# A change to a kernel

A Trainium2 kernel in raw Bass. Each change is traced through the code before it is run; then its result is given, and at the end why.

## The inputs

The reference program's inputs, by name, type and shape:

~~~text
L0_attn_x: float32 [4, 256, 256]
L0_attn_q_kernel: float32 [16, 256, 128]
L0_attn_kv_kernel: float32 [2, 8, 256, 128]
L0_attn_out_kernel: float32 [16, 128, 256]
L0_attn_q_norm_scale: float32 [128]
L0_attn_k_norm_scale: float32 [128]
L0_ffn_w_gate: float32 [256, 1024]
L0_ffn_w_up: float32 [256, 1024]
L0_ffn_w_down: float32 [1024, 256]
L1_attn_W_K: float32 [16, 128, 256]
L1_attn_W_Q: float32 [16, 128, 256]
L1_attn_W_V: float32 [16, 128, 256]
L1_attn_W_O: float32 [256, 2048]
L1_ffn_W1: float32 [1024, 256]
L1_ffn_W2: float32 [256, 1024]
L1_ffn_W3: float32 [1024, 256]
~~~

## The kernel

This version passes the check below. Parts that the changes do not touch are left out, as marked.

~~~python
from contextlib import ExitStack
import concourse.bass as bass
from concourse import mybir
F32 = mybir.dt.float32
F32R = mybir.dt.float32r
BF16 = mybir.dt.bfloat16
ALU = mybir.AluOpType
ACT = mybir.ActivationFunctionType
AX_X = mybir.AxisListType.X
P = 128
D = 256
NC = D // P
TOK = 1024
TILES = TOK // P
DH = 128
PAIRS = 8
UNITS = 8 * PAIRS
HID = 1024
LN_EPS = 1e-5
RMS_EPS = 1e-6
ATTN_SCALE = 0.08838834764831845
ROPE_BASE = 10000.0
LOW = -3.0e38
MASKED = -1.0e30
WA = (1024, 1536)
WA_FFN = 2048
WB = 512
WB_FFN = 1024
FIRST_SLOT, LOOP_FROM, LOOP_STEP, LOOPS, LAST_SLOT = -5, 11, 16, 3, 70
FIRST_TAIL = UNITS - 8 + 7
HI_HI, HI_LO, LO_HI = (0, 0), (0, 1), (1, 0)
PASSES = (HI_HI, HI_LO, LO_HI)
def live(it, c):
    return it is not None or 0 <= c < UNITS
def need(eng, sem, it, c, per=1):
    if it is not None:
        eng.wait_ge(sem, it * (LOOP_STEP * per) + max(c, 1))
    elif c > 0:
        eng.wait_ge(sem, c)
# ... lines 40 to 44 left out
def build(nc, x_in, wa, wax, wb, wdown0, w2t, consts, scales, out):
    with ExitStack() as ctx:
        def sb(name, shape, dt=F32):
            return ctx.enter_context(nc.sbuf_tensor(name, shape, dt))
        def sem(name):
            return ctx.enter_context(nc.semaphore(name))
        bank = [ctx.enter_context(nc.psum_tensor(f"bank{i}", [P, 512], F32)) for i in range(8)]
        S_BANK, PJ_BANK, TQ_BANK, PT_BANK, O_BANK, OP_BANK = 0, 2, 4, 5, 6, 7
# ... lines 53 to 57 left out
        a_w = [[sb(f"a_{part}{s}", [P, WA_FFN], F32R) for part in ("hi", "lo")] for s in range(2)]
        b_w = [[sb(f"b_{part}{s}", [P, WB_FFN], F32R) for part in ("hi", "lo")] for s in range(2)]
# ... lines 60 to 62 left out
        scores = sb("scores", [P, 2, 384])
# ... lines 64 to 83 left out
        had_r = sb("had_r", [P, P], F32R)
# ... lines 85 to 90 left out
        gate = sb("gate", [P, 2, 512])
        hid = qk[:, :, :].rearrange("p (b h) t -> p b (h t)", b=2).rearrange("p b (j t) -> p b j t", j=4)
        mag = v[:, 0, :, :].rearrange("p t d -> p (t d)").rearrange("p (j t) -> p j t", j=4)
        cmp = sb("cmp", [P, 6, 512], BF16)
        cnt = sb("cnt", [P, 4, 512], BF16)
        encf = [e[:, :, :].rearrange("p h t -> p (h t)").rearrange("p (j t) -> p j t", j=4) for e in enc]
        w2_a = sb("w2_a", [P, 8, D])
        w2_b = v[:, 1, :, :]
        w2_s = [sb("w2_hi", [P, 512], F32R), sb("w2_lo", [P, 512], F32R)]
        s_x = [sem(f"x_loaded{i}") for i in range(4)]
        s_ident, s_rope, s_mask = sem("identity_loaded"), sem("rotation_loaded"), sem("masks_loaded")
        s_scl, s_w2 = sem("scales_loaded"), sem("w2_loaded")
        s_zero, s_half, s_tab, s_scq, s_hadr = (sem(n) for n in ("zero_set", "half_set", "tables_made", "qscale_made", "had_copied"))
        ln = {n: sem("ln_" + n) for n in ("stats", "mv", "ve", "r", "xn", "turned", "hi", "lo")}
# ... lines 105 to 107 left out
        at = [{n: sem(f"L{L}_{n}") for n in names} for L in range(2)]
# ... lines 109 to 111 left out
        ff = [{n: sem(f"F{f}_{n}") for n in fnames} for f in range(2)]
        s_bf, s_w2hi, s_w2lo, s_hadmm, s_hadev = (sem(n) for n in ("butterfly", "w2_hi_made", "w2_lo_made", "had_product", "w2_made"))
# ... lines 114 to 131 left out
        def ln_pool(pool, st, t):
            i = 8 * st + t
            pool.wait_ge(ln["ve"], i + 1)
            nc.gpsimd.tensor_tensor(ln_r[:, t:t + 1], ln_ve[:, t:t + 1], neg_half[:, 0:1], ALU.pow).then_inc(ln["r"], 1)
        def ln_dve_scale(dve, st, t):
            i = 8 * st + t
            dve.wait_ge(ln["r"], i + 1)
            if i >= 4:
                dve.wait_ge(ln["turned"], i - 3)
            nc.vector.tensor_scalar(xn[:, t % 4, :], x[:, t, :], ln_mv[:, t, 0:1], ln_r[:, t:t + 1],
                                    ALU.subtract, ALU.mult).then_inc(ln["xn"], 1)
        def ln_pe(pe, st, t, bk):
            i = 8 * st + t
            pe.wait_ge(ln["xn"], i + 1)
            for c in range(NC):
                mm = pe.transpose(bank[bk][:, c * P:(c + 1) * P], xn[:, t % 4, c * P:(c + 1) * P], ident)
            mm.then_inc(ln["turned"], 1)
        def ln_act(act, st, t, bk):
            i = 8 * st + t
            act.wait_ge(ln["turned"], i + 1)
            src = bank[bk][:, 0:D].rearrange("p (c t) -> p c t", c=NC)
            nc.scalar.copy(xT[0][:, :, t * P:(t + 1) * P], src).then_inc(ln["hi"], 1)
        def ln_dve_lo(dve, st, t, bk):
            i = 8 * st + t
            dve.wait_ge(ln["hi"], i + 1)
            src = bank[bk][:, 0:D].rearrange("p (c t) -> p c t", c=NC)
            nc.vector.tensor_tensor(xT[1][:, :, t * P:(t + 1) * P], src, xT[0][:, :, t * P:(t + 1) * P].bitcast(F32),
                                    ALU.subtract).then_inc(ln["lo"], 1)
        def pe_slot(pe, L, it, c):
# ... lines 161 to 211 left out
            if L == 1:
                m = c + 5
                if live(it, m):
                    t, slot = m % 8, (m // 8) % 2
                    if it is None and m < 8:
                        pe.wait_ge(ln["lo"], 16 + m + 1)
                    need(pe, s["vev"], it, m)
                    for i, (g, (l, r)) in enumerate([(g, p) for g in range(NC) for p in PASSES]):
                        mm = pe.matmul(bank[TQ_BANK][:, 0:D], xT[l][:, g, t * P:(t + 1) * P],
# ... lines 221 to 249 left out
        def act_slot(act, L, it, c):
# ... lines 251 to 264 left out
            if live(it, m):
# ... lines 266 to 272 left out
                else:
                    half, w = t // 4, t % 4
                    need(act, s["scores"], it, m - t + 4 * half - 4)
                    nc.scalar.copy(qk[:, w, half * 512:(half + 1) * 512], bank[PJ_BANK + m % 2][:, :]).then_inc(s["qkev"], 1)
            if L == 0:
                m = c + 2
                if live(it, m):
# ... lines 280 to 284 left out
            if live(it, c):
# ... lines 286 to 289 left out
                for r, (c0, c1) in enumerate(((0, 128), (128, 384))):
                    scale = rms_r[:, 2 * b + r, hh:hh + 1] if L == 0 else float(DH) ** -0.5
                    nc.scalar.activation(probs[:, c % 4, c0:c1], scores[:, c % 2, c0:c1], ACT.Exp,
                                         bias=negmax[:, c % 2, r:r + 1], scale=scale,
                                         accum_out=rowsum[:, c % 4, r:r + 1]).then_inc(s["exp"], 1)
        def dve_slot(dve, L, it, c):
            s = at[L]
            m = c - 1
            if live(it, m):
                need(dve, s["exp"], it, 2 * m + 2, 2)
                nc.vector.reciprocal(rinv[:, m % 4, :], rowsum[:, m % 4, :]).then_inc(s["rinv"], 1)
                need(dve, s["rinv"], it, m + 1)
                for r, (c0, c1) in enumerate(((0, 128), (128, 384))):
                    nc.vector.tensor_scalar(probs[:, m % 4, c0:c1], probs[:, m % 4, c0:c1], rinv[:, m % 4, r:r + 1], None,
                                            ALU.mult).then_inc(s["pnorm"], 1)
            m = c - 7
            if live(it, m):
                t = m % 8
                need(dve, s["op"], it, m + 1)
                nc.vector.tensor_tensor(x[:, t, :], bank[OP_BANK][:, 0:D], x[:, t, :], ALU.add).then_inc(s["opadd"], 1)
            if live(it, c):
                u = c % 8
                b, hh = u // 2, u % 2
                need(dve, s["scores"], it, c + 1)
                need(dve, s["exp"], it, 2 * c - 2, 2)
            m = c - 4
            if live(it, m):
                w = m % 8
                need(dve, s["ehi"], it, m + 1)
                dst = slice((w // 2) * D, (w // 2 + 1) * D)
                nc.vector.tensor_tensor(enc[1][:, w % 2, dst], bank[O_BANK][:, 0:D], enc[0][:, w % 2, dst].bitcast(F32),
                                        ALU.subtract).then_inc(s["elo"], 1)
            if live(it, c):
                for r, (c0, c1) in enumerate(((0, 128), (128, 384))):
                    nc.vector.tensor_tensor_reduce(out=scores[:, c % 2, c0:c1], in0=bank[S_BANK + c % 2][:, c0:c1],
                                                   in1=mask[L][:, c0:c1], scale=1.0, scalar=LOW, op0=ALU.add, op1=ALU.max,
                                                   accum_out=rowmax[:, c % 2, r:r + 1]).then_inc(s["max"], 1)
            if live(it, c):
                need(dve, s["max"], it, 2 * c + 2, 2)
                if L == 0:
                    need(dve, s["rp"], it, c - hh + 2)
# ... lines 331 to 333 left out
                else:
                    nc.vector.tensor_scalar(negmax[:, c % 2, :], rowmax[:, c % 2, :], -float(DH) ** -0.5, None,
                                            ALU.mult).then_inc(s["nb"], 1)
            m = c + 4
            if live(it, m):
                t = m % 8
                if L == 0:
# ... lines 341 to 361 left out
        def split(hi, lo, src, eng, s_hi, wait, s_lo):
            nc.gpsimd.tensor_tensor(hi, src, zero[:, 0:1].broadcast_to(list(src.shape)), ALU.add).then_inc(s_hi, 1)
            wait()
            nc.gpsimd.tensor_tensor(lo, src, hi.bitcast(F32), ALU.subtract).then_inc(s_lo, 1)
# ... lines 366 to 411 left out
        def slots(eng, L, body, head, tail):
            for c in range(FIRST_SLOT, LOOP_FROM):
                body(eng, L, None, c)
                if c < FIRST_SLOT + 4:
                    head(c - FIRST_SLOT + 4)
            with eng.Fori(0, LOOPS) as it:
                for j in range(LOOP_STEP):
                    body(eng, L, it, LOOP_FROM + j)
            for c in range(LOOP_FROM + LOOP_STEP * LOOPS, LAST_SLOT + 1):
                body(eng, L, None, c)
                tail(c - FIRST_TAIL)
        def pe_gate_up(pe, f, k):
            s, L = ff[f], at[f]
            th, t = k // 2, k % 2
            base = 16 * f + 8
            for j in range(4):
                i = 4 * k + j
                r = i % 3
                if j == 0:
# ... lines 431 to 437 left out
                    pe.wait_ge(s["h"], i - 2)
                elif i == 0:
                    pe.wait_ge(L["max"], 2 * UNITS)
                elif i == 1:
                    pe.wait_ge(L["rot" if f == 0 else "qkev"], UNITS)
                else:
                    pe.wait_ge(L["ptev"], UNITS)
                    pe.wait_ge(ln["lo"], base + 4)
                for up in range(2):
# ... lines 447 to 452 left out
                if k == 0:
                    for tile in ((4,), (5, 6), (7,), ())[j]:
# ... lines 455 to 458 left out
                        else:
                            pe.wait_ge(ln["lo"], base + tile - 1)
                        ln_pe(pe, 2 * f + 1, tile, 6 + tile % 2)
        def pe_down(pe, f, k):
            s, L = ff[f], at[f]
            t = k % 2
            for tt in range(4):
                d = 4 * k + tt
                if tt == 0:
                    pe.wait_ge(s["hi"], 4 * k + 4)
                    pe.wait_ge(s["lo"], 4 * k + 4)
                    if k < 2:
                        pe.wait_ge(s["w"], pieces_until(f, f"b{t}"))
                if d < 2:
                    pe.wait_ge(ln["lo"], 16 * f + 16)
                if f == 0 and tt == 0 and k == 2:
                    pe.wait_ge(s_hadev, 2)
                if d >= 2:
                    pe.wait_ge(s["xadd"], d - 1)
                for q, (j, (l, r)) in enumerate([(j, p) for j in range(4) for p in PASSES]):
                    mm = pe.matmul(bank[6 + d % 2][:, 0:D], encf[l][:, j, tt * P:(tt + 1) * P],
                                   b_w[t][r][:, j * D:(j + 1) * D], start=q == 0, stop=q == 11)
                mm.then_inc(s["down"], 1)
        def pe_hadamard(pe, q):
            pe.wait_ge(s_w2lo, q + 1)
            pe.wait_ge(ff[0]["xadd"], (4, 8, 12, 12)[q])
            if q:
                pe.wait_ge(s_hadev, q)
            for r in range(2):
                mm = pe.matmul(bank[6][:, :], had_r[:, :], w2_s[r][:, :], start=r == 0, stop=r == 1)
            mm.then_inc(s_hadmm, 1)
        def pe_ffn0(pe):
            pe_gate_up(pe, 0, 0)
            pe_gate_up(pe, 0, 1)
            pe_gate_up(pe, 0, 2)
            pe_down(pe, 0, 0)
            pe_gate_up(pe, 0, 3)
            pe.wait_ge(s_hadr, 1)
            pe_hadamard(pe, 0)
            pe.wait_ge(s_hadev, 1)
            pe_down(pe, 0, 1)
            pe_hadamard(pe, 1)
            pe_down(pe, 0, 2)
            for t in range(4):
                pe.wait_ge(ff[0]["xadd"], 12)
                pe.wait_ge(s_hadev, 2)
                pe.wait_ge(ln["lo"], 16 + max(t - 1, 0))
                ln_pe(pe, 2, t, 6 + t % 2)
            pe.wait_ge(ln["lo"], 20)
            pe_hadamard(pe, 2)
            pe_hadamard(pe, 3)
            pe.wait_ge(s_hadev, 4)
            pe_down(pe, 0, 3)
        def pe_ffn1(pe):
            pe_gate_up(pe, 1, 0)
            pe_gate_up(pe, 1, 1)
# ... lines 515 to 520 left out
        def act_silu(act, f, i):
            s = ff[f]
            act.wait_ge(s["gate"], i + 1)
            if i >= 2:
                act.wait_ge(s["h"], i - 1)
            nc.scalar.activation(gate[:, i % 2, :], bank[2 * (i % 3)][:, :], ACT.Silu).then_inc(s["silu"], 1)
        def act_ln_gate(act, f):
            st = 2 * f + 1
            ln_act(act, st, 4, 6)
            act_silu(act, f, 0)
            ln_act(act, st, 5, 7)
            ln_act(act, st, 6, 6)
            act_silu(act, f, 1)
            ln_act(act, st, 7, 7)
            act_silu(act, f, 2)
            act_silu(act, f, 3)
        def act_hi(act, f, k):
            s = ff[f]
            if k == 0:
                act.wait_ge(at[f]["op"], UNITS)
            else:
                act.wait_ge(s["down"], 4 * k)
            for j in range(4):
                act.wait_ge(s["hs" if f == 0 else "h"], 4 * k + j + 1)
                nc.scalar.copy(encf[0][:, j, :], hid[:, k % 2, j, :]).then_inc(s["hi"], 1)
        def act_hadamard(act, q):
            act.wait_ge(s_hadmm, q + 1)
            nc.scalar.mul(w2_a[:, 2 * q:2 * q + 2, :].rearrange("p a d -> p (a d)"), bank[6][:, :],
                          float(HID) ** -0.5).then_inc(s_hadev, 1)
        def act_ffn0(act):
            s = ff[0]
            act_ln_gate(act, 0)
            for k in range(4):
                if k:
                    for j in range(4):
                        act_silu(act, 0, 4 * k + j)
                if k == 0:
                    act.wait_ge(at[0]["pv"], UNITS)
                for j in range(4):
                    act.wait_ge(s["h"], 4 * k + j + 1)
                    if k:
                        act.wait_ge(s["cmp"], 6 * k)
                    nc.scalar.activation(mag[:, j, :], hid[:, k % 2, j, :], ACT.Abs).then_inc(s["abs"], 1)
                if k == 3:
                    act_hadamard(act, 0)
                if k:
                    act_hi(act, 0, k - 1)
            act_hadamard(act, 1)
            for t in range(4):
                ln_act(act, 2, t, 6 + t % 2)
            act_hadamard(act, 2)
            act_hadamard(act, 3)
            act_hi(act, 0, 3)
        def act_ffn1(act):
            act_ln_gate(act, 1)
# ... lines 576 to 583 left out
        def dve_hidden(dve, f, i):
            s = ff[f]
            k, j = i // 4, i % 4
            dve.wait_ge(s["silu"], i + 1)
            dve.wait_ge(s["up"], i + 1)
            if i == 0:
                dve.wait_ge(at[f]["scores"], UNITS)
            if k >= 2:
                dve.wait_ge(s["hi"], 4 * k - 4)
                dve.wait_ge(s["lo"], 4 * k - 4)
            nc.vector.tensor_tensor(hid[:, k % 2, j, :], bank[2 * (i % 3) + 1][:, :], gate[:, i % 2, :],
                                    ALU.mult).then_inc(s["h"], 1)
        def dve_ln_hidden(dve, f):
            st = 2 * f + 1
            ln_dve_scale(dve, st, 7)
            ln_dve_lo(dve, st, 4, 6)
            dve_hidden(dve, f, 0)
            ln_dve_lo(dve, st, 5, 7)
            ln_dve_lo(dve, st, 6, 6)
            dve_hidden(dve, f, 1)
            ln_dve_lo(dve, st, 7, 7)
            dve_hidden(dve, f, 2)
            dve_hidden(dve, f, 3)
        def dve_xadd(dve, f, k, tt):
            s = ff[f]
            d, t = 4 * k + tt, 4 * (k // 2) + tt
            dve.wait_ge(s["down"], d + 1)
            nc.vector.tensor_tensor(x[:, t, :], bank[6 + d % 2][:, 0:D], x[:, t, :], ALU.add).then_inc(s["xadd"], 1)
            if f == 0 and k % 2 == 1:
                dve.wait_ge(s["xadd"], d + 1)
                ln_dve_stats(dve, 2, t)
        def dve_compare(dve, k, n):
            s = ff[0]
            a, b = ((0, 1), (0, 2), (1, 2), (0, 3), (1, 3), (2, 3))[n]
            dve.wait_ge(s["abs"], 4 * k + b + 1)
            nc.vector.tensor_tensor(cmp[:, n, :], mag[:, a, :], mag[:, b, :], ALU.is_ge).then_inc(s["cmp"], 1)
        s_cnt = sem("kept_counts")
        def dve_keep(dve, k, between=()):
            s = ff[0]
            C01, C02, C12, C03, C13, C23 = range(6)
            rules = ((C01, C02, C03, ALU.add, ALU.is_ge, 1.5), (C12, C13, C01, ALU.subtract, ALU.is_ge, 0.5),
                     (C02, C12, C23, ALU.subtract, ALU.is_lt, 0.5), (C03, C13, C23, ALU.add, ALU.is_lt, 1.5))
            dve.wait_ge(s["cmp"], 6 * k + 6)
            for j, (a, b, _, _, _, _) in enumerate(rules):
                nc.vector.tensor_tensor(cnt[:, j, :], cmp[:, a, :], cmp[:, b, :], ALU.add).then_inc(s_cnt, 1)
            for j, (_, _, c, op, _, _) in enumerate(rules):
                dve.wait_ge(s_cnt, 8 * k + j + 1)
                nc.vector.tensor_tensor(cnt[:, j, :], cnt[:, j, :], cmp[:, c, :], op).then_inc(s_cnt, 1)
            for j, (_, _, _, _, keep, than) in enumerate(rules):
                dve.wait_ge(s_cnt, 8 * k + 4 + j + 1)
                h = hid[:, k % 2, j, :]
                nc.vector.scalar_tensor_tensor(out=h, in0=cnt[:, j, :], scalar=than, in1=h, op0=keep,
                                               op1=ALU.mult).then_inc(s["hs"], 1)
                if between and j % 2 == 1:
                    between[j // 2]()
        def dve_ffn0(dve):
            dve_ln_hidden(dve, 0)
            for k in range(4):
                if k:
                    for j in range(4):
                        dve_hidden(dve, 0, 4 * k + j)
                for n in range(6):
                    if k >= 2 and n in (0, 2, 3, 5):
                        dve_xadd(dve, 0, k - 2, (0, 2, 3, 5).index(n))
                    dve_compare(dve, k, n)
                if k < 3:
                    dve_keep(dve, k)
            for t in range(4):
                ln_dve_scale(dve, 2, t)
            def two(tt):
                dve_xadd(dve, 0, 2, tt)
                dve_xadd(dve, 0, 2, tt + 1)
            two(0)
            dve_keep(dve, 3, (lambda: two(2), lambda: None))
            for t in range(4):
                ln_dve_lo(dve, 2, t, 6 + t % 2)
            for tt in range(4):
                dve_xadd(dve, 0, 3, tt)
                if tt:
                    ln_dve_scale(dve, 2, 3 + tt)
            ln_dve_scale(dve, 2, 7)
        def dve_ffn1(dve):
            s = ff[1]
            dve_ln_hidden(dve, 1)
# ... lines 668 to 704 left out
        def pool_tail(pool, f):
            def tail(t):
                n = t + FIRST_TAIL - (LOOP_FROM + LOOP_STEP * LOOPS)
                if n < 5:
                    pool_piece(pool, f, n)
                if t >= 0:
                    ln_pool(pool, 2 * f + 1, t)
            return tail
        def pool_lo(pool, k):
            s = ff[0]
            for j in range(4):
                pool.wait_ge(s["hi"], 4 * k + j + 1)
                pool.wait_ge(s["down"], 4 * k) if k else pool.wait_ge(at[0]["op"], UNITS)
                nc.gpsimd.tensor_tensor(encf[1][:, j, :], hid[:, k % 2, j, :], encf[0][:, j, :].bitcast(F32),
                                        ALU.subtract).then_inc(s["lo"], 1)
# ... lines 720 to 768 left out
        def _(pool):
# ... lines 770 to 780 left out
                                            ALU.mult).then_inc(s_tab, 1)
            for t in range(4, TILES):
                ln_pool(pool, 0, t)
            slots(pool, 0, pool_slot, lambda t: None, pool_tail(pool, 0))
            for n in range(5, len(pieces[0])):
                pool_piece(pool, 0, n)
            pool.wait_ge(s_ident, 16)
            nc.gpsimd.tensor_tensor(had_r[:, :], cst[:, 128:256], zero[:, 0:1].broadcast_to([P, P]), ALU.add).then_inc(s_hadr, 1)
            pool_lo(pool, 0)
            pool.wait_ge(s_w2, 16)
            src, dst, n = w2_a[:, :, :], w2_b, 0
            for h in (4, 2, 1):
                a = src.rearrange("p (g s h) d -> p g s (h d)", s=2, h=h)
                b = dst.rearrange("p (g s h) d -> p g s (h d)", s=2, h=h)
                nc.gpsimd.tensor_tensor(b[:, :, 0, :], a[:, :, 0, :], a[:, :, 1, :], ALU.add).then_inc(s_bf, 1)
                nc.gpsimd.tensor_tensor(b[:, :, 1, :], a[:, :, 0, :], a[:, :, 1, :], ALU.subtract).then_inc(s_bf, 1)
                n += 2
                pool.wait_ge(s_bf, n)
                src, dst = dst, src
            def w2_part(q):
                if q:
                    pool.wait_ge(s_hadmm, q)
                split(w2_s[0][:, :], w2_s[1][:, :], src[:, 2 * q:2 * q + 2, :].rearrange("p a d -> p (a d)"), pool, s_w2hi,
                      lambda: pool.wait_ge(s_w2hi, q + 1), s_w2lo)
            w2_part(0)
            pool_lo(pool, 1)
            pool.wait_ge(raw_as[1][0], 16)
            pool.wait_ge(ff[0]["up"], 12)
            w = WA[1] // 4
            for part in range(4):
                cs = slice(part * w, (part + 1) * w)
                split(a_w[0][0][:, cs], a_w[0][1][:, cs], raw_a[:, 0, cs], pool, at[1]["a0hi"],
                      lambda: pool.wait_ge(at[1]["a0hi"], part + 1), at[1]["a0"])
            pool_lo(pool, 2)
            for t in range(4):
                ln_pool(pool, 2, t)
            w2_part(1)
            w2_part(2)
            w2_part(3)
            pool_lo(pool, 3)
            for t in range(4, 8):
                ln_pool(pool, 2, t)
            slots(pool, 1, pool_slot, lambda t: None, pool_tail(pool, 1))
            for n in range(5, len(pieces[1])):
                pool_piece(pool, 1, n)
        @block.scalar
        def _(act):
            act.dma_start(cst[:, 0:256], consts[:, 0:256]).then_inc(s_ident, 16)
            act.dma_start(raw_a[:, 0, 0:WA[0]], wa[0][0]).then_inc(raw_as[0][0], 16)
            act.dma_start(scl[:, :, :], scales).then_inc(s_scl, 16)
            act.dma_start(cst[:, 256:768], consts[:, 256:768]).then_inc(s_rope, 16)
            act.dma_start(cst[:, 768:1536], consts[:, 768:1536]).then_inc(s_mask, 16)
            act.wait_ge(raw_as[0][0], 16)
            nc.scalar.copy(a_w[0][0][:, 0:WA[0]], raw_a[:, 0, 0:WA[0]]).then_inc(at[0]["a0hi"], 1)
            for t in range(4):
                ln_act(act, 0, t, 4 + t)
            for L in range(2):
                def tail(t):
                    if 2 <= t < 6:
                        if t == 2:
                            act.wait_ge(at[L]["proj"], UNITS)
                            if L == 1:
                                act.wait_ge(at[L]["vproj"], UNITS)
                        ln_act(act, 2 * L + 1, t - 2, TQ_BANK)
                slots(act, L, act_slot, lambda t: ln_act(act, 2 * L, t, 6 + t % 2), tail)
                (act_ffn0, act_ffn1)[L](act)
        @block.vector
        def _(dve):
# ... lines 849 to 867 left out
            for L in range(2):
                def tail(t):
                    if 0 <= t:
                        dve.wait_ge(at[L]["opadd"], UNITS - 8 + t + 1)
                        ln_dve_stats(dve, 2 * L + 1, t)
                    if 1 <= t:
                        ln_dve_scale(dve, 2 * L + 1, t - 1)
                    if 2 <= t < 6:
                        ln_dve_lo(dve, 2 * L + 1, t - 2, TQ_BANK)
                slots(dve, L, dve_slot, lambda t: ln_dve_lo(dve, 2 * L, t, 6 + t % 2), tail)
                (dve_ffn0, dve_ffn1)[L](dve)
        @block.tensor
        def _(pe):
            pe.wait_ge(s_ident, 16)
            for t in range(4):
                ln_pe(pe, 0, t, 4 + t)
            for L in range(2):
                def head(t):
                    if L == 0:
                        pe.wait_ge(ln["lo"], t - 1)
                    else:
                        pe.wait_ge(ff[0]["xadd"], 16)
                        pe.wait_ge(ln["lo"], 16 + t - 1)
                    ln_pe(pe, 2 * L, t, 6 + t % 2)
                def tail(t):
                    if 1 <= t < 5:
                        if t == 1:
                            pe.wait_ge(at[L]["tqev" if L == 0 else "vev"], UNITS)
                        else:
                            pe.wait_ge(ln["lo"], 8 * (2 * L + 1) + t - 1)
                        ln_pe(pe, 2 * L + 1, t - 1, TQ_BANK)
                slots(pe, L, pe_slot, head, tail)
                (pe_ffn0, pe_ffn1)[L](pe)
def shape_constants(np):
    i = np.arange(P)
# ... lines 903 to 919 left out
def kernel(**inputs):
# ... lines 921 to 951 left out
    d = {n: nc.dram_tensor(f"in_{n}", v.shape, F32, kind="ExternalInput").ap() for n, v in arrays.items()}
    out = nc.dram_tensor("out", (TOK, D), F32, kind="ExternalOutput").ap()
# ... lines 954 to 958 left out
~~~

## The check

Each version is built for the chip and then run in the instruction-level simulator with its race detector on. The run must end, and the outputs must be finite and agree with the reference within bounds. A version can fail by a data race, a semaphore race, a deadlock, NaN or inf, wrong values, a read of memory that it has not written, or a refusal by the build. The simulator fills memory that was never written with NaN and refuses most reads of bytes that still belong to an earlier tile.

## Change 1, to the kernel above

~~~diff
--- before.py
+++ after.py
@@ -28,6 +28,7 @@
 WB_FFN = 1024
 FIRST_SLOT, LOOP_FROM, LOOP_STEP, LOOPS, LAST_SLOT = -5, 11, 16, 3, 70
 FIRST_TAIL = UNITS - 8 + 7
+HEAD_DOWN = -4
 HI_HI, HI_LO, LO_HI = (0, 0), (0, 1), (1, 0)
 PASSES = (HI_HI, HI_LO, LO_HI)
 def live(it, c):
@@ -91,11 +92,12 @@
         gate = sb("gate", [P, 2, 512])
         hid = qk[:, :, :].rearrange("p (b h) t -> p b (h t)", b=2).rearrange("p b (j t) -> p b j t", j=4)
         mag = v[:, 0, :, :].rearrange("p t d -> p (t d)").rearrange("p (j t) -> p j t", j=4)
-        cmp = sb("cmp", [P, 6, 512], BF16)
-        cnt = sb("cnt", [P, 4, 512], BF16)
+        work = sb("work", [P, 2560])
+        bits = work[:, :].bitcast(BF16).rearrange("p (n t) -> p n t", t=512)
+        cmp, cnt = bits[:, 0:6, :], bits[:, 6:10, :]
         encf = [e[:, :, :].rearrange("p h t -> p (h t)").rearrange("p (j t) -> p j t", j=4) for e in enc]
         w2_a = sb("w2_a", [P, 8, D])
-        w2_b = v[:, 1, :, :]
+        w2_b = work[:, 0:8 * D].rearrange("p (a d) -> p a d", d=D)
         w2_s = [sb("w2_hi", [P, 512], F32R), sb("w2_lo", [P, 512], F32R)]
         s_x = [sem(f"x_loaded{i}") for i in range(4)]
         s_ident, s_rope, s_mask = sem("identity_loaded"), sem("rotation_loaded"), sem("masks_loaded")
@@ -214,7 +216,7 @@
                 if live(it, m):
                     t, slot = m % 8, (m // 8) % 2
                     if it is None and m < 8:
-                        pe.wait_ge(ln["lo"], 16 + m + 1)
+                        pe.wait_ge(ln["lo"], 16 + 4 * (m // 4 + 1))
                     need(pe, s["vev"], it, m)
                     for i, (g, (l, r)) in enumerate([(g, p) for g in range(NC) for p in PASSES]):
                         mm = pe.matmul(bank[TQ_BANK][:, 0:D], xT[l][:, g, t * P:(t + 1) * P],
@@ -273,6 +275,8 @@
                 else:
                     half, w = t // 4, t % 4
                     need(act, s["scores"], it, m - t + 4 * half - 4)
+                    if it is None and m in (0, 2):
+                        act.wait_ge(ff[0]["lo"], 12 + 2 * m)
                     nc.scalar.copy(qk[:, w, half * 512:(half + 1) * 512], bank[PJ_BANK + m % 2][:, :]).then_inc(s["qkev"], 1)
             if L == 0:
                 m = c + 2
@@ -292,9 +296,8 @@
                     nc.scalar.activation(probs[:, c % 4, c0:c1], scores[:, c % 2, c0:c1], ACT.Exp,
                                          bias=negmax[:, c % 2, r:r + 1], scale=scale,
                                          accum_out=rowsum[:, c % 4, r:r + 1]).then_inc(s["exp"], 1)
-        def dve_slot(dve, L, it, c):
-            s = at[L]
-            m = c - 1
+        def dve_normalise(dve, L, it, c):
+            s, m = at[L], c - 1
             if live(it, m):
                 need(dve, s["exp"], it, 2 * m + 2, 2)
                 nc.vector.reciprocal(rinv[:, m % 4, :], rowsum[:, m % 4, :]).then_inc(s["rinv"], 1)
@@ -302,29 +305,32 @@
                 for r, (c0, c1) in enumerate(((0, 128), (128, 384))):
                     nc.vector.tensor_scalar(probs[:, m % 4, c0:c1], probs[:, m % 4, c0:c1], rinv[:, m % 4, r:r + 1], None,
                                             ALU.mult).then_inc(s["pnorm"], 1)
-            m = c - 7
+        def dve_residual(dve, L, it, c):
+            s, m = at[L], c - 7
             if live(it, m):
-                t = m % 8
                 need(dve, s["op"], it, m + 1)
-                nc.vector.tensor_tensor(x[:, t, :], bank[OP_BANK][:, 0:D], x[:, t, :], ALU.add).then_inc(s["opadd"], 1)
-            if live(it, c):
-                u = c % 8
-                b, hh = u // 2, u % 2
-                need(dve, s["scores"], it, c + 1)
-                need(dve, s["exp"], it, 2 * c - 2, 2)
-            m = c - 4
+                nc.vector.tensor_tensor(x[:, m % 8, :], bank[OP_BANK][:, 0:D], x[:, m % 8, :], ALU.add).then_inc(s["opadd"], 1)
+        def dve_enc_lo(dve, L, it, c):
+            s, m = at[L], c - 4
             if live(it, m):
                 w = m % 8
                 need(dve, s["ehi"], it, m + 1)
                 dst = slice((w // 2) * D, (w // 2 + 1) * D)
                 nc.vector.tensor_tensor(enc[1][:, w % 2, dst], bank[O_BANK][:, 0:D], enc[0][:, w % 2, dst].bitcast(F32),
                                         ALU.subtract).then_inc(s["elo"], 1)
+        def dve_scores_wait(dve, L, it, c):
+            s = at[L]
             if live(it, c):
+                need(dve, s["scores"], it, c + 1)
+                need(dve, s["exp"], it, 2 * c - 2, 2)
+        def dve_maxima(dve, L, it, c):
+            s = at[L]
+            if live(it, c):
+                b, hh = c % 8 // 2, c % 2
                 for r, (c0, c1) in enumerate(((0, 128), (128, 384))):
                     nc.vector.tensor_tensor_reduce(out=scores[:, c % 2, c0:c1], in0=bank[S_BANK + c % 2][:, c0:c1],
                                                    in1=mask[L][:, c0:c1], scale=1.0, scalar=LOW, op0=ALU.add, op1=ALU.max,
                                                    accum_out=rowmax[:, c % 2, r:r + 1]).then_inc(s["max"], 1)
-            if live(it, c):
                 need(dve, s["max"], it, 2 * c + 2, 2)
                 if L == 0:
                     need(dve, s["rp"], it, c - hh + 2)
@@ -334,6 +340,20 @@
                 else:
                     nc.vector.tensor_scalar(negmax[:, c % 2, :], rowmax[:, c % 2, :], -float(DH) ** -0.5, None,
                                             ALU.mult).then_inc(s["nb"], 1)
+        def dve_slot(dve, L, it, c):
+            s = at[L]
+            if c < UNITS - 4:
+                dve_normalise(dve, L, it, c)
+                dve_residual(dve, L, it, c)
+                dve_scores_wait(dve, L, it, c)
+                dve_enc_lo(dve, L, it, c)
+                dve_maxima(dve, L, it, c)
+            else:
+                dve_scores_wait(dve, L, it, c)
+                dve_maxima(dve, L, it, c)
+                dve_normalise(dve, L, it, c)
+                dve_residual(dve, L, it, c)
+                dve_enc_lo(dve, L, it, c)
             m = c + 4
             if live(it, m):
                 t = m % 8
@@ -412,19 +432,18 @@
         def slots(eng, L, body, head, tail):
             for c in range(FIRST_SLOT, LOOP_FROM):
                 body(eng, L, None, c)
-                if c < FIRST_SLOT + 4:
-                    head(c - FIRST_SLOT + 4)
+                head(c)
             with eng.Fori(0, LOOPS) as it:
                 for j in range(LOOP_STEP):
                     body(eng, L, it, LOOP_FROM + j)
             for c in range(LOOP_FROM + LOOP_STEP * LOOPS, LAST_SLOT + 1):
                 body(eng, L, None, c)
                 tail(c - FIRST_TAIL)
-        def pe_gate_up(pe, f, k):
+        def pe_gate_up(pe, f, k, tiles=range(4)):
             s, L = ff[f], at[f]
             th, t = k // 2, k % 2
             base = 16 * f + 8
-            for j in range(4):
+            for j in tiles:
                 i = 4 * k + j
                 r = i % 3
                 if j == 0:
@@ -438,6 +457,8 @@
                     pe.wait_ge(s["h"], i - 2)
                 elif i == 0:
                     pe.wait_ge(L["max"], 2 * UNITS)
+                    if f == 1:
+                        pe.wait_ge(s_hadev, 4)
                 elif i == 1:
                     pe.wait_ge(L["rot" if f == 0 else "qkev"], UNITS)
                 else:
@@ -459,10 +480,10 @@
                         else:
                             pe.wait_ge(ln["lo"], base + tile - 1)
                         ln_pe(pe, 2 * f + 1, tile, 6 + tile % 2)
-        def pe_down(pe, f, k):
+        def pe_down(pe, f, k, tiles=range(4)):
             s, L = ff[f], at[f]
             t = k % 2
-            for tt in range(4):
+            for tt in tiles:
                 d = 4 * k + tt
                 if tt == 0:
                     pe.wait_ge(s["hi"], 4 * k + 4)
@@ -471,8 +492,6 @@
                         pe.wait_ge(s["w"], pieces_until(f, f"b{t}"))
                 if d < 2:
                     pe.wait_ge(ln["lo"], 16 * f + 16)
-                if f == 0 and tt == 0 and k == 2:
-                    pe.wait_ge(s_hadev, 2)
                 if d >= 2:
                     pe.wait_ge(s["xadd"], d - 1)
                 for q, (j, (l, r)) in enumerate([(j, p) for j in range(4) for p in PASSES]):
@@ -480,35 +499,36 @@
                                    b_w[t][r][:, j * D:(j + 1) * D], start=q == 0, stop=q == 11)
                 mm.then_inc(s["down"], 1)
         def pe_hadamard(pe, q):
+            pe.wait_ge(at[1]["max"], 2 * UNITS)
             pe.wait_ge(s_w2lo, q + 1)
-            pe.wait_ge(ff[0]["xadd"], (4, 8, 12, 12)[q])
-            if q:
-                pe.wait_ge(s_hadev, q)
+            if q >= 2:
+                pe.wait_ge(s_hadev, q - 1)
             for r in range(2):
-                mm = pe.matmul(bank[6][:, :], had_r[:, :], w2_s[r][:, :], start=r == 0, stop=r == 1)
+                mm = pe.matmul(bank[S_BANK + q % 2][:, :], had_r[:, :], w2_s[r][:, :], start=r == 0, stop=r == 1)
             mm.then_inc(s_hadmm, 1)
+        def pe_ln1(pe, t):
+            if t < 2:
+                pe.wait_ge(ff[0]["h"], 14)
+            elif t != 4:
+                pe.wait_ge(ln["lo"], 16 + t - 1)
+            if t == 4:
+                pe.wait_ge(ff[0]["h"], 16)
+            ln_pe(pe, 2, t, 2 - 2 * (t // 4) + t % 2)
         def pe_ffn0(pe):
             pe_gate_up(pe, 0, 0)
             pe_gate_up(pe, 0, 1)
-            pe_gate_up(pe, 0, 2)
+            pe_gate_up(pe, 0, 2, (0, 1, 2))
             pe_down(pe, 0, 0)
-            pe_gate_up(pe, 0, 3)
-            pe.wait_ge(s_hadr, 1)
-            pe_hadamard(pe, 0)
-            pe.wait_ge(s_hadev, 1)
+            pe_gate_up(pe, 0, 2, (3,))
+            pe_gate_up(pe, 0, 3, (0, 1))
             pe_down(pe, 0, 1)
-            pe_hadamard(pe, 1)
-            pe_down(pe, 0, 2)
-            for t in range(4):
-                pe.wait_ge(ff[0]["xadd"], 12)
-                pe.wait_ge(s_hadev, 2)
-                pe.wait_ge(ln["lo"], 16 + max(t - 1, 0))
-                ln_pe(pe, 2, t, 6 + t % 2)
-            pe.wait_ge(ln["lo"], 20)
-            pe_hadamard(pe, 2)
-            pe_hadamard(pe, 3)
-            pe.wait_ge(s_hadev, 4)
-            pe_down(pe, 0, 3)
+            pe_gate_up(pe, 0, 3, (2, 3))
+            pe_ln1(pe, 0)
+            pe_ln1(pe, 1)
+            pe_down(pe, 0, 2, (0, 1))
+            pe_ln1(pe, 2)
+            pe_ln1(pe, 3)
+            pe_down(pe, 0, 2, (2, 3))
         def pe_ffn1(pe):
             pe_gate_up(pe, 1, 0)
             pe_gate_up(pe, 1, 1)
@@ -545,31 +565,33 @@
                 nc.scalar.copy(encf[0][:, j, :], hid[:, k % 2, j, :]).then_inc(s["hi"], 1)
         def act_hadamard(act, q):
             act.wait_ge(s_hadmm, q + 1)
-            nc.scalar.mul(w2_a[:, 2 * q:2 * q + 2, :].rearrange("p a d -> p (a d)"), bank[6][:, :],
+            nc.scalar.mul(w2_a[:, 2 * q:2 * q + 2, :].rearrange("p a d -> p (a d)"), bank[S_BANK + q % 2][:, :],
                           float(HID) ** -0.5).then_inc(s_hadev, 1)
+        def act_abs(act, i):
+            k, j = i // 4, i % 4
+            act.wait_ge(ff[0]["h"], i + 1)
+            if i == 0:
+                act.wait_ge(at[0]["pv"], UNITS)
+            elif k and j == 0:
+                act.wait_ge(ff[0]["cmp"], 6 * k)
+            nc.scalar.activation(mag[:, j, :], hid[:, k % 2, j, :], ACT.Abs).then_inc(ff[0]["abs"], 1)
         def act_ffn0(act):
-            s = ff[0]
             act_ln_gate(act, 0)
-            for k in range(4):
-                if k:
-                    for j in range(4):
-                        act_silu(act, 0, 4 * k + j)
-                if k == 0:
-                    act.wait_ge(at[0]["pv"], UNITS)
-                for j in range(4):
-                    act.wait_ge(s["h"], 4 * k + j + 1)
-                    if k:
-                        act.wait_ge(s["cmp"], 6 * k)
-                    nc.scalar.activation(mag[:, j, :], hid[:, k % 2, j, :], ACT.Abs).then_inc(s["abs"], 1)
-                if k == 3:
-                    act_hadamard(act, 0)
-                if k:
-                    act_hi(act, 0, k - 1)
-            act_hadamard(act, 1)
+            for i in range(4):
+                act_abs(act, i)
+            for k in range(3):
+                i = 4 * (k + 1)
+                act_silu(act, 0, i)
+                act_silu(act, 0, i + 1)
+                act_silu(act, 0, i + 2)
+                act_abs(act, i)
+                act_abs(act, i + 1)
+                act_silu(act, 0, i + 3)
+                act_abs(act, i + 2)
+                act_hi(act, 0, k)
+                act_abs(act, i + 3)
             for t in range(4):
-                ln_act(act, 2, t, 6 + t % 2)
-            act_hadamard(act, 2)
-            act_hadamard(act, 3)
+                ln_act(act, 2, t, 2 + t % 2)
             act_hi(act, 0, 3)
         def act_ffn1(act):
             act_ln_gate(act, 1)
@@ -589,8 +611,8 @@
             if i == 0:
                 dve.wait_ge(at[f]["scores"], UNITS)
             if k >= 2:
-                dve.wait_ge(s["hi"], 4 * k - 4)
-                dve.wait_ge(s["lo"], 4 * k - 4)
+                dve.wait_ge(s["hi"], 4 * k - 8 + j + 1)
+                dve.wait_ge(s["lo"], 4 * k - 8 + j + 1)
             nc.vector.tensor_tensor(hid[:, k % 2, j, :], bank[2 * (i % 3) + 1][:, :], gate[:, i % 2, :],
                                     ALU.mult).then_inc(s["h"], 1)
         def dve_ln_hidden(dve, f):
@@ -618,50 +640,63 @@
             dve.wait_ge(s["abs"], 4 * k + b + 1)
             nc.vector.tensor_tensor(cmp[:, n, :], mag[:, a, :], mag[:, b, :], ALU.is_ge).then_inc(s["cmp"], 1)
         s_cnt = sem("kept_counts")
-        def dve_keep(dve, k, between=()):
-            s = ff[0]
-            C01, C02, C12, C03, C13, C23 = range(6)
-            rules = ((C01, C02, C03, ALU.add, ALU.is_ge, 1.5), (C12, C13, C01, ALU.subtract, ALU.is_ge, 0.5),
-                     (C02, C12, C23, ALU.subtract, ALU.is_lt, 0.5), (C03, C13, C23, ALU.add, ALU.is_lt, 1.5))
-            dve.wait_ge(s["cmp"], 6 * k + 6)
-            for j, (a, b, _, _, _, _) in enumerate(rules):
-                nc.vector.tensor_tensor(cnt[:, j, :], cmp[:, a, :], cmp[:, b, :], ALU.add).then_inc(s_cnt, 1)
-            for j, (_, _, c, op, _, _) in enumerate(rules):
-                dve.wait_ge(s_cnt, 8 * k + j + 1)
-                nc.vector.tensor_tensor(cnt[:, j, :], cnt[:, j, :], cmp[:, c, :], op).then_inc(s_cnt, 1)
-            for j, (_, _, _, _, keep, than) in enumerate(rules):
+        C01, C02, C12, C03, C13, C23 = range(6)
+        KEEP = ((C01, C02, C03, ALU.add, ALU.is_ge, 1.5), (C12, C13, C01, ALU.subtract, ALU.is_ge, 0.5),
+                (C02, C12, C23, ALU.subtract, ALU.is_lt, 0.5), (C03, C13, C23, ALU.add, ALU.is_lt, 1.5))
+        def dve_count(dve, k, step):
+            for j, (a, b, c, op, _, _) in enumerate(KEEP):
+                if step == 0:
+                    if j == 0:
+                        dve.wait_ge(ff[0]["cmp"], 6 * k + 6)
+                    nc.vector.tensor_tensor(cnt[:, j, :], cmp[:, a, :], cmp[:, b, :], ALU.add).then_inc(s_cnt, 1)
+                else:
+                    dve.wait_ge(s_cnt, 8 * k + j + 1)
+                    nc.vector.tensor_tensor(cnt[:, j, :], cnt[:, j, :], cmp[:, c, :], op).then_inc(s_cnt, 1)
+        def dve_keep(dve, k):
+            for j, (_, _, _, _, keep, than) in enumerate(KEEP):
                 dve.wait_ge(s_cnt, 8 * k + 4 + j + 1)
                 h = hid[:, k % 2, j, :]
                 nc.vector.scalar_tensor_tensor(out=h, in0=cnt[:, j, :], scalar=than, in1=h, op0=keep,
-                                               op1=ALU.mult).then_inc(s["hs"], 1)
-                if between and j % 2 == 1:
-                    between[j // 2]()
+                                               op1=ALU.mult).then_inc(ff[0]["hs"], 1)
         def dve_ffn0(dve):
             dve_ln_hidden(dve, 0)
-            for k in range(4):
-                if k:
-                    for j in range(4):
-                        dve_hidden(dve, 0, 4 * k + j)
-                for n in range(6):
-                    if k >= 2 and n in (0, 2, 3, 5):
-                        dve_xadd(dve, 0, k - 2, (0, 2, 3, 5).index(n))
+            for k in range(3):
+                i = 4 * (k + 1)
+                for n in range(4):
                     dve_compare(dve, k, n)
-                if k < 3:
-                    dve_keep(dve, k)
-            for t in range(4):
-                ln_dve_scale(dve, 2, t)
-            def two(tt):
-                dve_xadd(dve, 0, 2, tt)
-                dve_xadd(dve, 0, 2, tt + 1)
-            two(0)
-            dve_keep(dve, 3, (lambda: two(2), lambda: None))
-            for t in range(4):
-                ln_dve_lo(dve, 2, t, 6 + t % 2)
-            for tt in range(4):
-                dve_xadd(dve, 0, 3, tt)
-                if tt:
-                    ln_dve_scale(dve, 2, 3 + tt)
-            ln_dve_scale(dve, 2, 7)
+                dve_hidden(dve, 0, i)
+                for n in range(4, 6):
+                    dve_compare(dve, k, n)
+                dve_count(dve, k, 0)
+                dve_hidden(dve, 0, i + 1)
+                dve_count(dve, k, 1)
+                if k == 2:
+                    for tt in range(4):
+                        dve_xadd(dve, 0, 1, tt)
+                dve_hidden(dve, 0, i + 2)
+                if k == 1:
+                    for tt in range(4):
+                        dve_xadd(dve, 0, 0, tt)
+                dve_keep(dve, k)
+                if k == 2:
+                    for t in range(4):
+                        ln_dve_scale(dve, 2, t)
+                dve_hidden(dve, 0, i + 3)
+            ln_dve_lo(dve, 2, 0, 2)
+            ln_dve_lo(dve, 2, 1, 3)
+            for n in range(4):
+                dve_compare(dve, 3, n)
+            dve_xadd(dve, 0, 2, 0)
+            ln_dve_lo(dve, 2, 2, 2)
+            ln_dve_lo(dve, 2, 3, 3)
+            dve_compare(dve, 3, 4)
+            dve_xadd(dve, 0, 2, 1)
+            dve_compare(dve, 3, 5)
+            dve_count(dve, 3, 0)
+            dve_xadd(dve, 0, 2, 2)
+            dve_count(dve, 3, 1)
+            dve_xadd(dve, 0, 2, 3)
+            dve_keep(dve, 3)
         def dve_ffn1(dve):
             s = ff[1]
             dve_ln_hidden(dve, 1)
@@ -709,7 +744,34 @@
                     pool_piece(pool, f, n)
                 if t >= 0:
                     ln_pool(pool, 2 * f + 1, t)
+                if f == 1 and 1 <= t <= 3:
+                    w2_part(pool, t)
             return tail
+        def w2_part(pool, q):
+            if q:
+                pool.wait_ge(s_hadmm, q)
+            split(w2_s[0][:, :], w2_s[1][:, :], w2_b[:, 2 * q:2 * q + 2, :].rearrange("p a d -> p (a d)"), pool, s_w2hi,
+                  lambda: pool.wait_ge(s_w2hi, q + 1), s_w2lo)
+        def pool_head(c):
+            if c == HEAD_DOWN:
+                for t in range(4, 8):
+                    ln_pool(nc.gpsimd, 2, t)
+            if c == 1:
+                nc.gpsimd.wait_ge(s_w2, 16)
+                nc.gpsimd.wait_ge(ff[0]["hs"], 16)
+            if 1 <= c <= 6:
+                n = c - 1
+                src, dst = ((w2_a, w2_b), (w2_b, w2_a))[n // 2 % 2]
+                h = 4 >> n // 2
+                a = src[:, :, :].rearrange("p (g s h) d -> p g s (h d)", s=2, h=h)
+                b = dst[:, :, :].rearrange("p (g s h) d -> p g s (h d)", s=2, h=h)
+                if n >= 2:
+                    nc.gpsimd.wait_ge(s_bf, 2 * (n // 2))
+                nc.gpsimd.tensor_tensor(b[:, :, n % 2, :], a[:, :, 0, :], a[:, :, 1, :],
+                                        (ALU.add, ALU.subtract)[n % 2]).then_inc(s_bf, 1)
+            if c == 7:
+                nc.gpsimd.wait_ge(s_bf, 6)
+                w2_part(nc.gpsimd, 0)
         def pool_lo(pool, k):
             s = ff[0]
             for j in range(4):
@@ -781,28 +843,12 @@
                                             ALU.mult).then_inc(s_tab, 1)
             for t in range(4, TILES):
                 ln_pool(pool, 0, t)
-            slots(pool, 0, pool_slot, lambda t: None, pool_tail(pool, 0))
+            slots(pool, 0, pool_slot, lambda c: None, pool_tail(pool, 0))
             for n in range(5, len(pieces[0])):
                 pool_piece(pool, 0, n)
             pool.wait_ge(s_ident, 16)
             nc.gpsimd.tensor_tensor(had_r[:, :], cst[:, 128:256], zero[:, 0:1].broadcast_to([P, P]), ALU.add).then_inc(s_hadr, 1)
             pool_lo(pool, 0)
-            pool.wait_ge(s_w2, 16)
-            src, dst, n = w2_a[:, :, :], w2_b, 0
-            for h in (4, 2, 1):
-                a = src.rearrange("p (g s h) d -> p g s (h d)", s=2, h=h)
-                b = dst.rearrange("p (g s h) d -> p g s (h d)", s=2, h=h)
-                nc.gpsimd.tensor_tensor(b[:, :, 0, :], a[:, :, 0, :], a[:, :, 1, :], ALU.add).then_inc(s_bf, 1)
-                nc.gpsimd.tensor_tensor(b[:, :, 1, :], a[:, :, 0, :], a[:, :, 1, :], ALU.subtract).then_inc(s_bf, 1)
-                n += 2
-                pool.wait_ge(s_bf, n)
-                src, dst = dst, src
-            def w2_part(q):
-                if q:
-                    pool.wait_ge(s_hadmm, q)
-                split(w2_s[0][:, :], w2_s[1][:, :], src[:, 2 * q:2 * q + 2, :].rearrange("p a d -> p (a d)"), pool, s_w2hi,
-                      lambda: pool.wait_ge(s_w2hi, q + 1), s_w2lo)
-            w2_part(0)
             pool_lo(pool, 1)
             pool.wait_ge(raw_as[1][0], 16)
             pool.wait_ge(ff[0]["up"], 12)
@@ -811,16 +857,12 @@
                 cs = slice(part * w, (part + 1) * w)
                 split(a_w[0][0][:, cs], a_w[0][1][:, cs], raw_a[:, 0, cs], pool, at[1]["a0hi"],
                       lambda: pool.wait_ge(at[1]["a0hi"], part + 1), at[1]["a0"])
-            pool_lo(pool, 2)
-            for t in range(4):
-                ln_pool(pool, 2, t)
-            w2_part(1)
-            w2_part(2)
-            w2_part(3)
+                if part == 1:
+                    for t in range(4):
+                        ln_pool(pool, 2, t)
+                    pool_lo(pool, 2)
             pool_lo(pool, 3)
-            for t in range(4, 8):
-                ln_pool(pool, 2, t)
-            slots(pool, 1, pool_slot, lambda t: None, pool_tail(pool, 1))
+            slots(pool, 1, pool_slot, pool_head, pool_tail(pool, 1))
             for n in range(5, len(pieces[1])):
                 pool_piece(pool, 1, n)
         @block.scalar
@@ -835,14 +877,22 @@
             for t in range(4):
                 ln_act(act, 0, t, 4 + t)
             for L in range(2):
+                def head(c):
+                    if L == 0 and c < -1:
+                        ln_act(act, 0, c + 9, 6 + (c + 1) % 2)
+                    elif L == 1 and HEAD_DOWN < c < HEAD_DOWN + 3:
+                        for t in (4, 5) if c == HEAD_DOWN + 1 else (6, 7):
+                            ln_act(act, 2, t, t % 2)
                 def tail(t):
+                    if L == 1 and 1 <= t < 5:
+                        act_hadamard(act, t - 1)
                     if 2 <= t < 6:
                         if t == 2:
                             act.wait_ge(at[L]["proj"], UNITS)
                             if L == 1:
                                 act.wait_ge(at[L]["vproj"], UNITS)
                         ln_act(act, 2 * L + 1, t - 2, TQ_BANK)
-                slots(act, L, act_slot, lambda t: ln_act(act, 2 * L, t, 6 + t % 2), tail)
+                slots(act, L, act_slot, head, tail)
                 (act_ffn0, act_ffn1)[L](act)
         @block.vector
         def _(dve):
@@ -874,7 +924,19 @@
                         ln_dve_scale(dve, 2 * L + 1, t - 1)
                     if 2 <= t < 6:
                         ln_dve_lo(dve, 2 * L + 1, t - 2, TQ_BANK)
-                slots(dve, L, dve_slot, lambda t: ln_dve_lo(dve, 2 * L, t, 6 + t % 2), tail)
+                def head(c):
+                    if L == 0 and c < -1:
+                        ln_dve_lo(dve, 0, c + 9, 6 + (c + 1) % 2)
+                    elif L == 1 and c == HEAD_DOWN:
+                        for tt in range(4):
+                            dve_xadd(dve, 0, 3, tt)
+                            if tt:
+                                ln_dve_scale(dve, 2, 3 + tt)
+                        ln_dve_scale(dve, 2, 7)
+                    elif L == 1 and HEAD_DOWN < c < HEAD_DOWN + 3:
+                        for t in (4, 5) if c == HEAD_DOWN + 1 else (6, 7):
+                            ln_dve_lo(dve, 2, t, t % 2)
+                slots(dve, L, dve_slot, head, tail)
                 (dve_ffn0, dve_ffn1)[L](dve)
         @block.tensor
         def _(pe):
@@ -882,13 +944,15 @@
             for t in range(4):
                 ln_pe(pe, 0, t, 4 + t)
             for L in range(2):
-                def head(t):
-                    if L == 0:
-                        pe.wait_ge(ln["lo"], t - 1)
-                    else:
-                        pe.wait_ge(ff[0]["xadd"], 16)
-                        pe.wait_ge(ln["lo"], 16 + t - 1)
-                    ln_pe(pe, 2 * L, t, 6 + t % 2)
+                def head(c):
+                    if L == 0 and c < -1:
+                        pe.wait_ge(ln["lo"], c + 8)
+                        ln_pe(pe, 0, c + 9, 6 + (c + 1) % 2)
+                    elif L == 1 and c == HEAD_DOWN:
+                        pe_down(pe, 0, 3)
+                    elif L == 1 and HEAD_DOWN < c < HEAD_DOWN + 3:
+                        for t in (4, 5) if c == HEAD_DOWN + 1 else (6, 7):
+                            pe_ln1(pe, t)
                 def tail(t):
                     if 1 <= t < 5:
                         if t == 1:
@@ -896,6 +960,8 @@
                         else:
                             pe.wait_ge(ln["lo"], 8 * (2 * L + 1) + t - 1)
                         ln_pe(pe, 2 * L + 1, t - 1, TQ_BANK)
+                        if L == 1:
+                            pe_hadamard(pe, t - 1)
                 slots(pe, L, pe_slot, head, tail)
                 (pe_ffn0, pe_ffn1)[L](pe)
 def shape_constants(np):
~~~

### Trace

1. Hunks in order.
 - `HEAD_DOWN = -4`: a slot number.
 - `cmp`, `cnt`, `w2_b` become views of `work` [P, 2560] F32; `w2_b` leaves `v[:, 1]`.
 - `pe_slot`: the L=1 value product waits on `ln["lo"]` in groups of four.
 - `act_slot`: copies into `qk` at m = 0 and 2 wait on `ff[0]["lo"]`.
 - `dve_slot` is cut into five helpers, with another order from c = 60.
 - `slots` calls `head(c)` for each prologue slot.
 - `pe_gate_up`, `pe_down` take `tiles`; for f=1, i=0 adds `s_hadev` 4.
 - `pe_hadamard`, `act_hadamard` move to banks 0/1; `pe_ln1` transposes into banks 2, 3, 0, 1.
 - `pe_ffn0`, `act_ffn0`, `dve_ffn0` are reordered; `dve_hidden` waits per j.
 - Pool: butterfly into `pool_head`, `w2_part` 1..3 into the tail, `ln_pool` and `pool_lo` moved.
 - Heads and tails of ACT, DVE and PE for L=1 take the last down block, LN tiles 4 to 7 and the Hadamard products.

2. Does the new `work` view overlap live data? `cmp` takes 6*512*2 = 6144 bytes and `cnt` 4096, together 10240 = 2560*4. `w2_b` takes the first 8192. Its first write is in `pool_head` at c=1, after `nc.gpsimd.wait_ge(ff[0]["hs"], 16)`. The 16th `hs` is `dve_keep(3)` j=3, later on VectorE's queue than every compare and count. The Trainium skill describes VectorE as strict FIFO, and each keep itself waits on `s_cnt`, so the old bits are finished with. Butterfly n=0,1 goes a to b, n=2,3 b to a, n=4,5 a to b, with h = 4, 2, 1 and a wait of `s_bf` 2 and 4 at the turns. The result ends in `w2_b`, which `w2_part` reads after `s_bf` 6. This place closes.

3. Can `hid` be overwritten by the L=1 `qk` copies? `hid` block 0 is rows 0 and 1, block 1 rows 2 and 3. Copy m=0 waits `lo` 12 (k=2 finished), copy m=2 waits `lo` 16 (k=3 finished). ACT's own reads are covered by the same waits, since `pool_lo` waits for `hi` before each `lo`. Closed for the printed lines.

4. LN banks in ffn0. Gate and up i=13 use banks 2,3; i=14 use 4,5; i=15 use 0,1. `pe_ln1(0)` and `(1)` take banks 2,3 after `h` 14; t=2 waits `lo` 17, t=3 waits 18. t=4 takes bank 0 after `h` 16, and t=6 waits 21. The release values match the indices. Whether the first scores product into bank 0 follows `lo` of tile 6 depends on left-out lines of `pe_slot`; no finding is drawn there.

5. Does ffn0 deadlock? PE issues gate/up 8..10, down 0..3, i=11, i=12,13, down 4..7, i=14,15. Down 0 needs `hi` 4: ACT does `act_hi(0, 0)` in its k=0 trip, fed by `dve_keep(0)`, which stands before `dve_hidden(7)`. Down 4 needs `hi` 8, from ACT's k=1 trip, after `silu` 11, whose gate product i=11 precedes down 4. The four `dve_xadd(0, 1, tt)` precede `dve_hidden(14)`, and gate i=14 follows down 7. `ln_dve_scale(2, 0..3)` needs Pool's `ln_pool`, placed after split part 1, itself needing `up` 12 (i=11) and a raw load. Down 8 needs `lo` 12, `pool_lo(2)`, right after those four. ffn0 drains.

6. L=1 head. PE at c=-4 issues down 12..15, needing `hi` 16 and `lo` 16, both queued before the slots. DVE at c=-4 does the four adds and scales 4..7; Pool's `ln_pool` 4..7 stands at the same c. `turned` needs at most 20 for tile 7, met by tiles 0..3. At c=-3 and -2 PE transposes 4,5 then 6,7, with ACT copies and DVE remainders alongside. Value product m=4 at c=-1 waits `lo` 24, which follows. No cycle appears in the printed lines; `pool_slot` is left out.

7. L=1 tail: slot numbers. The tail gets t = c - 63, c from 59 to 70. By then `ln["hi"]` and `ln["lo"]` stand at 24: three stages of eight tiles. In the tail, ACT does

 `if L == 1 and 1 <= t < 5: act_hadamard(act, t - 1)`

 before `ln_act(act, 2 * L + 1, t - 2, TQ_BANK)`, which begins at t=2. PE does, at t ≥ 2, `pe.wait_ge(ln["lo"], 8 * (2 * L + 1) + t - 1)`, then `ln_pe`, then `pe_hadamard(pe, t - 1)`.

8. Trip t=1. PE waits `vev` 64, transposes tile 0 of stage 3, then runs product q=0 in bank 0, after `max` 128 and `s_w2lo` 1 (from c=7). `s_hadmm` becomes 1. ACT's `act_hadamard(0)` waits `s_hadmm` 1 and passes. Pool's `w2_part(1)` waits 1 and passes. The `max` wait is safe, since unit 63's maxima are in DVE slot 63.

9. Trip t=2. Does everything still advance?
 - PE first waits `ln["lo"]` ≥ 24 + 2 - 1 = 25. Product q=1 stands behind this wait.
 - The 25th `lo` is `ln_dve_lo(dve, 3, 0, TQ_BANK)` in DVE's t=2, which begins `dve.wait_ge(ln["hi"], i + 1)`, i=24, so `hi` 25.
 - The 25th `hi` is ACT's `ln_act(act, 3, 0, TQ_BANK)` at t=2.
 - Ahead of it on ACT stands `act_hadamard(act, 1)`, which begins `act.wait_ge(s_hadmm, q + 1)`, so `s_hadmm` 2.
 - `s_hadmm` reaches 2 only by `pe_hadamard(pe, 1)`, behind PE's wait for `lo` 25.
 
 The circle is PE (lo 25), DVE (hi 25), ACT (hadmm 2), PE.

10. Could some other increment open the circle? `ln["lo"]` is raised only in `ln_dve_lo` and `ln["hi"]` only in `ln_act`, among the printed lines. Stage 0 gives four tiles at start and four in the head; stage 1 four in the tail and four in `act_ln_gate`; stage 2 four in ffn0 and four in the head. That is 24 exactly, so 25 cannot be present early. `s_hadmm` has one producer. PE reorders only weight loads, as the Trainium skill says; products keep program order, and waits on ACT and DVE keep their queue order. So no engine can step past its wait, whatever the timing.

11. Remaining places. `pe_gate_up` for f=1 waits `s_hadev` 4, later than the stop. The L=0 head gives t = c + 9 = 4..7 in banks 6, 7, 6, 7 with `lo` c + 8 = t - 1, as before.

12. Ranking: the circle at t=2 of the second layer's tail is certain on every schedule. The bank 0 handover and pool weight pieces rest on unseen lines and are only possible. The forecast is a hang: PE, DVE and ACT stop for ever in slot 65 of layer 1.

Verdict before the run: it deadlocks (chance of passing: 3 in 100).

### Result

The version deadlocked.

~~~text
DeadlockException: Deadlock detected!
simulate(): machine quiescent with 21 timeline(s) still parked — deadlock:
  core 0 I-1026: parked on SemWait { wait: SyncWait { sync_type: semaphore, id: 223, ant_name: Some("had_product"), wait_mode: sem_ge_imm, wait_value: Some(2), wait_reg: None }, receive_overhead_ns: 35 }
  core 0 I-195: parked on SemWait { wait: SyncWait { sync_type: semaphore, id: 219, ant_name: Some("F1_xadd"), wait_mode: sem_ge_imm, wait_value: Some(8), wait_reg: None }, receive_overhead_ns: 0 }
  core 0 I-2303: parked on SemWait { wait: SyncWait { sync_type: semaphore, id: 223, ant_name: Some("had_product"), wait_mode: sem_ge_imm, wait_value: Some(2), wait_reg: None }, receive_overhead_ns: 8 }
[cut]
~~~

## Trying a fix

Step 9 found this circle. The message's two waits for `had_product` 2 fit `act_hadamard(act, 1)` and Pool's `w2_part(pool, 2)`; `F1_xadd` 8 is a later consumer. The list is cut. ACT must issue `ln_act` for tile t - 2 before its Hadamard wait.

~~~diff
--- before.py
+++ after.py
@@ -885,6 +885,4 @@
                             ln_act(act, 2, t, t % 2)
                 def tail(t):
-                    if L == 1 and 1 <= t < 5:
-                        act_hadamard(act, t - 1)
                     if 2 <= t < 6:
                         if t == 2:
@@ -893,4 +891,6 @@
                                 act.wait_ge(at[L]["vproj"], UNITS)
                         ln_act(act, 2 * L + 1, t - 2, TQ_BANK)
+                    if L == 1 and 1 <= t < 5:
+                        act_hadamard(act, t - 1)
                 slots(act, L, act_slot, head, tail)
                 (act_ffn0, act_ffn1)[L](act)
~~~

With `ln_act` first, `hi` 25 to 27 precede the waits for `s_hadmm` 2 to 4, so PE gets `lo` 25 to 27 and issues each product. Pool's `ln_pool` also precedes `w2_part` in each trip, and `s_hadev` 1 and 2 arrive in time. The remaining risk is a race or a second hang that the stop hid, likely around the left-out `pool_piece` and its use of `w2_a`; a pass is more likely. Chance of passing: 82 in 100.

The patched version passed the check.

The run confirms that putting `ln_act` before `act_hadamard` in ACT's layer 1 tail ends the hang; the patched version was not run on a chip. The patch cures the fault and keeps every part of the change. It gives up only ACT taking a Hadamard product ahead of that trip's LN copy. The forecast's worry about `pool_piece` was a guess at left-out lines, and the run raised no fault there.

## Why change 1 failed

The rule comes from the code: each engine meets its waits in program order, so no wait may stand ahead of an increment on its own engine that the awaited signal needs. The two chains need not stand in the same order everywhere: in the patched trip t=2, PE transposes tile 1 before product 1 and ACT copies tile 1 after it, and no ring closes, since PE waits there only for tile 0. Before the change both engines kept one order: `pe_ffn0` and `act_ffn0` both put Hadamard product 1 ahead of the four LN tiles and products 2 and 3 after them. A chip would hang too: the Trainium skill, in "Debugging Trainium Hangs", names unsatisfiable semaphore waits as a cause.

The trace in hindsight. The forecast of the trace was right. Step 9 decided it, and step 10 excluded another source by the count of 24, which recounts correctly. Pool's wait in `w2_part(pool, 2)` at t=2 was not listed in the trace, but it is a follower.

Steps 4 and 6 leave the bank 0 handover and `pool_slot` to left-out lines. The patched version keeps those lines, and its run raised no fault there in the simulator; it settles nothing about the chip.

To carry over. When work is interleaved into per-trip tails on several engines, compare the order of the two chains on each engine within one trip: a wait placed ahead of an increment that its own producer needs closes a ring.
